# A change to a kernel

A Trainium2 kernel in raw Bass. Each change is traced through the code before it is run; then its result is given, and at the end why.

## The inputs

From the reference program:

~~~python
kernel_name = 'mk_seq_preln_d1_jaxref_r8_92c32f'
~~~

The reference program's inputs, by name, type and shape:

~~~text
L0_attn_x: float32 [16, 256, 128]
L0_attn_norm_w: float32 [128]
L0_attn_op_w: float32 [128, 128]
L0_attn_op_b: float32 [128]
L0_attn_f_in_w: float32 [514, 64]
L0_attn_f_conv_w: float32 [384, 4]
L0_attn_f_conv_b: float32 [384]
L0_attn_f_dt_bias: float32 [2]
L0_attn_f_A_log: float32 [2]
L0_attn_f_D: float32 [2]
L0_attn_f_gnorm_w: float32 [128]
L0_attn_f_outp_w: float32 [64, 128]
L0_attn_b_in_w: float32 [514, 64]
L0_attn_b_conv_w: float32 [384, 4]
L0_attn_b_conv_b: float32 [384]
L0_attn_b_dt_bias: float32 [2]
L0_attn_b_A_log: float32 [2]
L0_attn_b_D: float32 [2]
L0_attn_b_gnorm_w: float32 [128]
L0_attn_b_outp_w: float32 [64, 128]
L0_ffn_gate_w: float32 [64, 128]
L0_ffn_gate_bias: float32 [64]
L0_ffn_Wg: float32 [64, 88, 128]
L0_ffn_Wu: float32 [64, 88, 128]
L0_ffn_Wd: float32 [64, 128, 88]
L0_ffn_Sg: float32 [176, 128]
L0_ffn_Su: float32 [176, 128]
L0_ffn_Sd: float32 [128, 176]
~~~

## The kernel

This version passes the check below. Parts that the changes do not touch are left out, as marked.

~~~python
from contextlib import ExitStack
import concourse.bass as bass
from concourse import mybir
F32 = mybir.dt.float32
F32R = mybir.dt.float32r
ALU = mybir.AluOpType
ACT = mybir.ActivationFunctionType
X = mybir.AxisListType.X
P = 128
B, L, C = 16, 256, 128
T = B * L
HALF = C // 2
JT = L // P
NT = T // P
NHD = 2
HD = 64
LB = L + P
KCONV = 4
E, I, TOPK, NG, TOPG, SCALE = 64, 88, 8, 8, 4, 2.5
EPG = E // NG
SI = 2 * I
RC = E * I // P
SC = -(-SI // P)
NC = RC + SC
TB = 512
NB = T // TB
BT = TB // P
WCOLS = 3 * NC * P
WSTEP = WCOLS // (2 * B)
LAG = 3
HS = 256
PIECES = 24
EPS = 1e-5
TAPS = (((3, 2), (1, 0)), ((2, 3), (0, 1)))
LOWEST = -3.0e38
NCOL = 2 * (3 * KCONV + 3) + 7 + 4
CW, CB = (0, 15), (12, 27)
NWS = (30, 31)
NWN = 32
DCOL = (33, 34)
GN = (35, 36)
WDT = 37
ROW_DTB, ROW_ALOG, ROW_OPB, ROW_GB, NROW = 0, 4, 8, 8 + C, 8 + C + E
K_SCAN, K_TRI, NK = 0, LB, LB + NG * NG
def bidirectional_mamba_moe(nc, x_d, cols_d, rows_d, inw_d, mo_d, gwt_d, wall_d, const_d, out_d):
    decay_d = nc.dram_tensor("decay_scratch", (2 * NHD, T), F32, kind="Internal").ap()
    x2_d = nc.dram_tensor("x2_scratch", (T, C), F32, kind="Internal").ap()
    with ExitStack() as ctx:
        def sb(name, shape, dt=F32):
            return ctx.enter_context(nc.sbuf_tensor(name, shape, dt))
        def sem(name):
            return ctx.enter_context(nc.semaphore(name))
# ... lines 53 to 71 left out
        ARENA = 11850
        arena = sb("arena", [P, ARENA])
        used = [0]
        def cut(*shape):
# ... lines 76 to 82 left out
            if len(shape) == 2:
                return v.rearrange("p (a b) -> p a b", a=shape[0])
            if len(shape) == 3:
                return v.rearrange("p (a b c) -> p a b c", a=shape[0], b=shape[1])
            return v
        cols = cut(NCOL)
        mo_w = cut(2, P)
# ... lines 90 to 130 left out
        def x_block(n):
            if n in (4, 5):
                return w_stage[:, n - 4, 0:BT * C].rearrange("p (j c) -> p j c", j=BT)
            at = (n % 6) * BT
            return x_ring[:, at:at + BT, :]
        used[0] = mamba_end
        x2t = cut(BT, C)
# ... lines 138 to 186 left out
        bank = [ctx.enter_context(nc.psum_tensor(f"bank{i}", [P, 512], F32)) for i in range(8)]
# ... lines 188 to 243 left out
        x2_half = sem("x2_half")
        x2_ready = sem("x2_ready")
        x2_out = [sem(f"x2_out{i}") for i in range(2)]
        w_in = [sem(f"w_in{i}") for i in range(2)]
# ... lines 248 to 250 left out
        x2_in = sem("x2_in")
        stat2_ready = sem("stat2_ready")
        mv2_ready = sem("mv2_ready")
        rs2_half = sem("rs2_half")
# ... lines 255 to 259 left out
        x2T_copied = sem("x2T_copied")
        x3lo_ready = sem("x3lo_ready")
        logits_ready = sem("logits_ready")
        nexp_ready = sem("nexp_ready")
        route_link = sem("route_link")
        rwp_ready = sem("rwp_ready")
        rwT_ready = sem("rwT_ready")
        rwb_ready = sem("rwb_ready")
        up_ready = sem("up_ready")
        gate_ready = sem("gate_ready")
        s_ready = sem("s_ready")
        a_ready = sem("a_ready")
        hp_ready = sem("hp_ready")
        hv_ready = sem("hv_ready")
        hhi_ready = sem("hhi_ready")
        lop_ready = sem("lop_ready")
        lov_ready = sem("lov_ready")
        down_done = sem("down_done")
        ob_ready = sem("ob_ready")
        out_sent = sem("out_sent")
        block = ctx.enter_context(nc.Block())
        def sequences(eng, body):
            body(0, 0, 0)
            body(1, 0, 1)
            with eng.Fori(0, B // 2 - 2) as k:
                body(k * 2 + 2, k + 1, 0)
                body(k * 2 + 3, k + 1, 1)
            body(14, 7, 0)
            body(15, 7, 1)
        def blocks(eng, body):
            with eng.Fori(0, NB // 2 - 1) as k:
                body(k * 2, 0, True)
                body(k * 2 + 1, 1, True)
            body(NB - 2, 0, True)
            body(NB - 1, 1, False)
        def x3_bank(n):
            return 0 if isinstance(n, int) and n == 0 else 6
        def logit_bank(n):
            return 4 if isinstance(n, int) and n == 0 else 6
        def last(b, n):
            return isinstance(b, int) and b >= B - n
        def last_block(n, k):
            return isinstance(n, int) and n >= NB - k
        def barrier(eng, s):
            eng.sem_inc(s, 1)
            eng.wait_ge(s, 5)
        def bc(ap, axis, n):
            v = ap.unsqueeze(axis)
            shape = list(v.shape)
            shape[axis] = n
            return v.to_broadcast(shape)
        @block.sync
        def _(sp):
            sp.dma_start(cols, cols_d).then_inc(inw_in, 16)
            sp.dma_start(inw, inw_d).then_inc(inw_in, 16)
            x_v = x_d.rearrange("(n p) c -> p n c", p=P)
            for n in range(NB):
                if n >= 6:
                    sp.wait_ge(xproT_ready, n - 5)
                sp.dma_start(x_block(n), x_v[:, BT * n:BT * n + BT, :]).then_inc(x_all_in[n], 16)
                if n == 0:
                    sp.dma_start(scan_eye[:, :], const_d[:, K_SCAN:K_SCAN + LB]).then_inc(eye_in, 16)
                if n == 5:
                    sp.dma_start(rows[:, :], rows_d.partition_broadcast(P).rearrange("p a c -> p (a c)")).then_inc(params_in, 16)
                    sp.dma_start(mo_sb[0:HALF, :, :], mo_d).then_inc(params_in, 16)
                    sp.dma_start(gwt, gwt_d).then_inc(params_in, 16)
                    sp.dma_start(tri[:, :], const_d[:, K_TRI:NK]).then_inc(params_in, 16)
            x_seq = x_d.rearrange("(b j p) c -> p b j c", p=P, j=JT)
            x2_seq = x2_d.rearrange("(b j p) c -> p b j c", p=P, j=JT)
            def load_x(b, par):
                sp.dma_start(xt[par], x_seq[:, bass.ds(b, 1), :, :].rearrange("p o j c -> p (o j) c")).then_inc(x_in[par], 16)
            def load_decay(b, d):
                spans = (((1, 1, L - 1), (L + 1, P + 1, P - 1)), ((0, 0, P - 1), (P, 0, L - 1)))[d]
                for col, t, n in spans:
                    src = decay_d[NHD * d:NHD * d + NHD, bass.ds(b * L + t, n)].partition_broadcast(P)
                    sp.dma_start(decay[d][:, :, col:col + n], src).then_inc(decay_in[d], 16)
            x2_blk = x2_d.rearrange("(n j p) c -> p n j c", p=P, j=BT)
            def load_x2(n):
                sp.dma_start(x2t, x2_blk[:, bass.ds(n, 1), :, :].rearrange("p o j c -> p (o j) c")).then_inc(x2_in, 16)
            def load_w(b, j):
                sp.dma_start(w_stage[:, j, :], wall_d[:, bass.ds(b * (2 * WSTEP) + j * WSTEP, WSTEP)]).then_inc(w_in[j], 16)
# ... lines 341 to 352 left out
            def body(b, half, par):
                if isinstance(b, int) and b == B - 2:
                    sp.wait_ge(x2_out[0], 16)
                    sp.wait_ge(x2_out[1], 16)
                    load_x2(0)
                if not (isinstance(b, int) and b == 0):
                    for j in range(2):
                        sp.wait_ge(wlo_ready, b * 2 + j - 1)
                        load_w(b, j)
                if not last(b, 2):
                    sp.wait_ge(base_half, b * 2 + 2)
                    sp.wait_ge(u_ready, b * 2 + 2)
                    load_x(b + 2, par)
                if not last(b, 1):
                    for d in range(2):
                        sp.wait_ge(l_ready, b * 2 + d + 1)
                        load_decay(b + 1, d)
                if not (isinstance(b, int) and b == 0):
                    store_x2(b - 1, 1 - par)
            def store_x2(b, par):
                sp.wait_ge(x2_ready, b * 2 + 2)
                sp.dma_start(x2_seq[:, bass.ds(b, 1), :, :].rearrange("p o j c -> p (o j) c"), base[par]).then_inc(x2_out[par], 16)
            sequences(sp, body)
# ... lines 376 to 384 left out
            def out_body(n, par, more):
                if not last_block(n, 2):
                    sp.wait_ge(x2T_ready, n + 2)
                    sp.wait_ge(x3_ready, n * BT + 2 * BT)
                    load_x2(n + 2)
                sp.wait_ge(ob_ready, n + 3)
                sp.dma_start(out_blk[:, bass.ds(n, 1), :].rearrange("c o t -> c (o t)"), ob).then_inc(out_sent, 16)
# ... lines 392 to 394 left out
        def _(pool):
# ... lines 396 to 399 left out
            pool.memset(eps_t[:, :], EPS).then_inc(init_done, 1)
            for par in range(2):
                for part in (stack_hi, stack_lo):
                    pool.memset(part[par][0][:, 0:3].bitcast(mybir.dt.uint32), 0).then_inc(pads_ready, 1)
                    pool.memset(part[par][1][:, L - 1:L + 2].bitcast(mybir.dt.uint32), 0).then_inc(pads_ready, 1)
            pool.wait_ge(init_done, 5)
            for n in range(NB):
                pool.wait_ge(mv_ready, n * BT + BT)
                tokens = x_block(n)
                pool.tensor_tensor(tokens, tokens, bc(mv[:, n * BT:n * BT + BT, 0], 2, C), ALU.subtract).then_inc(centered, 1)
            pool.wait_ge(dt_ready, NB)
            for d, (c0, c1_) in enumerate(((0, L), (P - 1, LB - 1))):
                pool.memset(decay[d][:, :, c0:c0 + 1], 0.0).then_inc(pads_ready, 1)
                pool.memset(decay[d][:, :, c1_:c1_ + 1], 0.0).then_inc(pads_ready, 1)
            def y2(b, d):
                pool.wait_ge(y1_ready, b * 2 + d + 1)
                pool.wait_ge(silu_ready, b * 8 + 4 * d + 4)
                pool.tensor_tensor(yT[d], yT[d], szT[d], ALU.mult).then_inc(y2_ready, 1)
            def rms_factor(b):
                pool.wait_ge(msq_ready, b + 1)
                pool.tensor_tensor(rms, rms, half_neg[:, 0:2 * JT], ALU.pow).then_inc(rms_ready, 1)
            def rstd2(n):
                pool.wait_ge(mv2_ready, n * BT + BT)
                pool.tensor_tensor(rs2[:, 0, :], mv2[:, :, 1], eps_t[:, :], ALU.add).then_inc(rs2_half, 1)
                pool.wait_ge(rs2_half, n + 1)
                pool.tensor_tensor(rs2[:, 1, :], rs2[:, 0, :], half_neg[:, 0:BT], ALU.pow).then_inc(rs2_ready, 1)
            def low_part(b, j):
                pool.wait_ge(whi_ready, b * 2 + j + 1)
                at = bass.ds(b * (2 * WSTEP) + j * WSTEP, WSTEP)
                pool.tensor_tensor(w_lo[:, at], w_stage[:, j, :], w_hi[:, at].bitcast(F32), ALU.subtract).then_inc(wlo_ready, 1)
            def body(b, half, par):
                start = isinstance(b, int) and b == 0
                if not start:
                    y2(b - 1, 1)
                pool.wait_ge(base_half, b * 2 + 2)
                pool.tensor_tensor(base[par], base[par], bc(rows[:, ROW_OPB:ROW_OPB + C], 1, JT), ALU.add).then_inc(base_ready, 1)
                if isinstance(b, int) and b == B - 2:
                    rstd2(0)
                if not last(b, 2):
                    low_part(b, 0)
                if not start:
                    rms_factor(b - 1)
                if not last(b, 2):
                    low_part(b, 1)
                y2(b, 0)
            sequences(pool, body)
            y2(15, 1)
            low_part(14, 0)
            low_part(14, 1)
            rms_factor(15)
            low_part(15, 0)
            low_part(15, 1)
            pool.sem_inc(lop_ready, 2)
            pool.wait_ge(rms_ready, B)
            barrier(pool, mamba_over)
            def hidden(q, c):
                pool.wait_ge(a_ready, q + 1)
                pool.wait_ge(s_ready, q + 1)
                pool.wait_ge(lop_ready, q + 1)
                pool.tensor_tensor(h_t[c % 2][:, 0:HS], a_t[c % 2][:, 0:HS], s_t[c % 2][:, 0:HS], ALU.mult).then_inc(hp_ready, 1)
            hidden(0, 0)
            def blk(n, par, more):
                for c in range(NC):
                    q = n * NC + c
                    if more and c == 6:
                        rstd2(n + 1)
                    if more or c + 1 < NC:
                        hidden(q + 1, c + 1)
                    pool.wait_ge(hhi_ready, q + 1)
                    pool.tensor_tensor(h_lo[c % 2][:, 0:HS], h_t[c % 2][:, 0:HS], h_hi[c % 2][:, 0:HS].bitcast(F32), ALU.subtract).then_inc(lop_ready, 1)
            blocks(pool, blk)
        @block.scalar
        def _(act):
            act.wait_ge(inw_in, 32)
            act.wait_ge(init_done, 2)
            for g in range(3):
                for pair in range(2):
                    for s in range(2):
                        k = CW[1] + KCONV * g + TAPS[1][pair][s]
                        act.activation(wnat[:, 1, 2 * g + pair, HALF * s:HALF * s + HALF], inw[:, 1, 1 + g, :],
                                       ACT.Copy, scale=cols[:, k:k + 1])
# ... lines 481 to 508 left out
            def stacks(b, par):
                act.wait_ge(t_ready, b + 1)
                f, r = stack_hi[par]
                T0, T1 = bank[4][:, 0:L], bank[4][:, L:2 * L]
                act.activation(f[0:HALF, 2:2 + L], T0[0:HALF, :], ACT.Copy).then_inc(stack_ready, 1)
                act.activation(f[HALF:P, 3:3 + L], T0[HALF:P, :], ACT.Copy).then_inc(stack_ready, 1)
                act.activation(r[HALF:P, 0:L], T1[HALF:P, :], ACT.Copy).then_inc(stack_ready, 1)
                act.activation(r[0:HALF, 0:L - 1], T1[0:HALF, 1:L], ACT.Copy).then_inc(stack_ready, 1)
            def silus(b, d):
                start = isinstance(b, int) and b == 0
                if not start:
                    act.wait_ge(y1_ready, b * 2 + d - 1)
                    act.wait_ge(xtok_ready, b * 2 + d - 1)
                    act.wait_ge(g_ready, b * 2 + d - 1)
                    act.wait_ge(y2_ready, b * 2 + d - 1)
                act.wait_ge(proj_ready, b * 4 + 2 * d + 1)
                bias = cols[:, CB[d]:CB[d] + 3]
                p0, p1 = bank[2 * d], bank[2 * d + 1]
                act.activation(xT[d], p0[:, 0:L], ACT.Silu, bias=bias[:, 0:1]).then_inc(silu_ready, 1)
                act.activation(bT[d], p0[:, L:2 * L], ACT.Silu, bias=bias[:, 1:2]).then_inc(silu_ready, 1)
                act.wait_ge(proj_ready, b * 4 + 2 * d + 2)
                act.activation(cT[d], p1[:, 0:L], ACT.Silu, bias=bias[:, 2:3]).then_inc(silu_ready, 1)
                act.activation(szT[d], p1[:, L:2 * L], ACT.Silu).then_inc(silu_ready, 1)
            def squares(b, d):
                act.wait_ge(y2_ready, b * 2 + d + 1)
                if not (isinstance(b, int) and b == 0):
                    act.wait_ge(ssq_ready, b)
                act.activation(ysqT[d], yT[d], ACT.Square).then_inc(ysq_ready, 1)
            def residual(b, half, par):
                if isinstance(b, int) and b == 0:
                    act.wait_ge(norm_ready, 1)
                act.wait_ge(x_in[par], half * 16 + 16)
                if not (isinstance(b, int) and b < 2):
                    act.wait_ge(x2_out[par], half * 16)
                for j in range(JT):
                    act.activation(base[par][:, j, :], xt[par][:, j, :], ACT.Identity, bias=c2[:, bass.ds(b * JT + j, 1)],
                                   scale=c1[:, bass.ds(b * JT + j, 1)]).then_inc(base_half, 1)
            def x3_high(n, par):
                act.wait_ge(x3T_ready, n + 1)
                act.activation(x3_hi[par][:, :], bank[x3_bank(n)][:, :], ACT.Copy).then_inc(x3hi_ready, 1)
            def x2_copy(n, par):
                act.wait_ge(x2T_ready, n + 1)
                if not (isinstance(n, int) and n == 0):
                    act.wait_ge(ob_ready, n + 1)
                act.activation(x2T[par], bank[7][:, :], ACT.Copy).then_inc(x2T_copied, 1)
            def gate_exp(n):
                act.wait_ge(logits_ready, n + 1)
                act.activation(nexp, bank[logit_bank(n)][:, 0:BT * E].rearrange("p (a b) -> p a b", a=BT), ACT.Exp, scale=-1.0).then_inc(nexp_ready, 1)
            def high_part(b, j):
                act.wait_ge(w_in[j], b * 16 + 16)
                act.activation(w_hi[:, bass.ds(b * (2 * WSTEP) + j * WSTEP, WSTEP)], w_stage[:, j, :], ACT.Copy).then_inc(whi_ready, 1)
            stacks(0, 0)
            act.wait_ge(arg_ready, 1)
            act.activation(sp_arg, sp_abs, ACT.Exp, scale=-1.0).then_inc(dec_ready, 1)
            act.wait_ge(decT_ready, 1)
            act.activation(decT, bank[7][:, L:L + P], ACT.Copy).then_inc(decT_copied, 1)
            def body(b, half, par):
                start = isinstance(b, int) and b == 0
                silus(b, 0)
                if isinstance(b, int) and b == B - 1:
                    gate_exp(0)
                if not start:
                    squares(b - 1, 0)
                if not last(b, 1):
                    if not start:
                        act.wait_ge(proj_ready, b * 4)
                    stacks(b + 1, 1 - par)
                if not start:
                    squares(b - 1, 1)
                residual(b, half, par)
                if not last(b, 2):
                    high_part(b, 0)
                silus(b, 1)
                if isinstance(b, int) and b == B - 2:
                    x3_high(0, 0)
                if isinstance(b, int) and b == B - 1:
                    act.wait_ge(proj_ready, 4 * B)
                    high_part(B - 2, 0)
                    high_part(B - 2, 1)
                if not last(b, 2):
                    high_part(b, 1)
            sequences(act, body)
            squares(15, 0)
            squares(15, 1)
            high_part(15, 0)
            high_part(15, 1)
            def rw_copy(n, par):
                act.wait_ge(rwT_ready, n + 1)
                act.activation(rwb[par], bank[7][:, :], ACT.Copy).then_inc(rwb_ready, 1)
            def silu(q, c):
                act.wait_ge(gate_ready, q + 1)
                act.activation(s_t[c % 2], bank[c % 2][:, :], ACT.Silu).then_inc(s_ready, 1)
            x2_copy(0, 0)
            silu(0, 0)
            rw_copy(0, 0)
            act.wait_ge(rwb_ready, 1)
            barrier(act, mamba_over)
            def blk(n, par, more):
                for c in range(NC):
                    q = n * NC + c
                    if more:
                        if c == 12:
                            x3_high(n + 1, 1 - par)
                        if c == 13:
                            x2_copy(n + 1, 1 - par)
                        if c == 16:
                            gate_exp(n + 1)
                        if c == 42:
                            rw_copy(n + 1, 1 - par)
                    if more or c + 1 < NC:
                        silu(q + 1, c + 1)
                    act.wait_ge(hp_ready, q + 1)
                    act.wait_ge(hv_ready, q + 1)
# ... lines 622 to 625 left out
        def _(dve):
            links = [0]
            def link(ins):
                links[0] += 1
                ins.then_inc(link_v, 1)
                dve.wait_ge(link_v, links[0])
            factors = mean_rms.rearrange("p n k -> p (n k)")
            def normed(b, half, par):
                dve.wait_ge(x_in[par], half * 16 + 16)
                for j in range(JT):
                    src = bc(xt[par][:, j, :].rearrange("p (d c) -> p d c", d=2), 2, 2)
                    i = b * JT + j
                    dve.tensor_scalar(u2[:, j, :].rearrange("p (d r c) -> p d r c", d=2, r=2), src,
                                      factors[:, bass.ds(i * 2, 1)], factors[:, bass.ds(i * 2 + 1, 1)],
                                      ALU.subtract, ALU.mult).then_inc(u_ready, 1)
# ... lines 641 to 705 left out
            dve.tensor_tensor(gw_lo[:, :], gwt, gw_hi[:, :].bitcast(F32), ALU.subtract).then_inc(gw_ready, 1)
            def stack_low(b, par):
                dve.wait_ge(stack_ready, b * 4 + 4)
                fh, rh = (t[:, :].bitcast(F32) for t in stack_hi[par])
                f, r = stack_lo[par]
                T0, T1 = bank[4][:, 0:L], bank[4][:, L:2 * L]
                dve.tensor_tensor(f[0:HALF, 2:2 + L], T0[0:HALF, :], fh[0:HALF, 2:2 + L], ALU.subtract).then_inc(stacklo_ready, 1)
                dve.tensor_tensor(f[HALF:P, 3:3 + L], T0[HALF:P, :], fh[HALF:P, 3:3 + L], ALU.subtract).then_inc(stacklo_ready, 1)
                dve.tensor_tensor(r[HALF:P, 0:L], T1[HALF:P, :], rh[HALF:P, 0:L], ALU.subtract).then_inc(stacklo_ready, 1)
                dve.tensor_tensor(r[0:HALF, 0:L - 1], T1[0:HALF, 1:L], rh[0:HALF, 0:L - 1], ALU.subtract).then_inc(stacklo_ready, 1)
            def scan(b, d):
                if not (isinstance(b, int) and b == 0):
                    dve.wait_ge(y_ready, b * 2 + d - 1)
                else:
                    dve.wait_ge(pads_ready, 12)
                dve.wait_ge(decay_in[d], b * 32 + 32)
                way = slice(None, None, 1 if d == 0 else -1)
                for h in range(NHD):
                    ins = dve.tensor_tensor_scan(lmask[d][:, h, way], decay[d][:, h, way], scan_eye[:, way],
                                                 0.0, ALU.mult, ALU.add)
                ins.then_inc(l_ready, 1)
            def xdt_step(b, d):
                dve.wait_ge(xtok_ready, b * 2 + d + 1)
                if not (isinstance(b, int) and b == 0):
                    dve.wait_ge(y_ready, b * 2 + d - 1)
                dtv = dt_all.rearrange("p (b j) h -> p b j h", j=JT)[:, bass.ds(b, 1), :, NHD * d:NHD * d + NHD]
                dtv = dtv.rearrange("p o j h -> p (o j) h")
                dve.tensor_tensor(xdt[d], bank[5][:, 0:L].rearrange("p (j h c) -> p j h c", j=JT, h=NHD),
                                  bc(dtv, 3, HD), ALU.mult).then_inc(xdt_ready, 1)
            def m_step(b, d):
                dve.wait_ge(g_ready, b * 2 + d + 1)
                dve.wait_ge(l_ready, b * 2 + d + 1)
                dve.tensor_tensor(lmask[d], bc(bank[6][:, 0:LB], 1, NHD), lmask[d], ALU.mult).then_inc(m_ready, 1)
            def y1(b, d):
                dve.wait_ge(y_ready, b * 2 + d + 1)
                dve.wait_ge(silu_ready, b * 8 + 4 * d + 1)
                if not (isinstance(b, int) and b == 0):
                    dve.wait_ge(out_ready, b)
                    dve.wait_ge(ysq_ready, b * 2)
                dve.scalar_tensor_tensor(yT[d], xT[d], cols[:, DCOL[d]:DCOL[d] + 1], bank[7][:, 0:L],
                                         ALU.mult, ALU.add).then_inc(y1_ready, 1)
            def mean_square(b):
                dve.wait_ge(ssq_ready, b + 1)
                dve.wait_ge(x2_ready, b * 2)
                dve.tensor_scalar(rms, bank[7][:, L:L + 2 * JT], 1.0 / C, EPS, ALU.mult, ALU.add).then_inc(msq_ready, 1)
            def x2_step(b, par):
                dve.wait_ge(out_ready, b + 1)
                dve.wait_ge(rms_ready, b + 1)
                dve.wait_ge(base_ready, b + 1)
                for d in range(2):
                    for j in range(JT):
                        m = d * JT + j
                        dve.scalar_tensor_tensor(base[par][:, j, :], bank[4][:, m * P:m * P + P], rms[:, m:m + 1],
                                                 base[par][:, j, :], ALU.mult, ALU.add)\
                           .then_inc(x2_half if d == 0 else x2_ready, 1)
                    if d == 0:
                        dve.wait_ge(x2_half, b * 2 + 2)
            ROUTE = 34
            g8 = "p t (g e) -> p (t g) e"
            def route(n, piece):
                r = n * ROUTE
                def step(k, *ins):
                    if k > 1:
                        dve.wait_ge(route_link, r + k - 1)
                    op, *operands = ins
                    op(*operands).then_inc(route_link, 1)
                ch = choice.rearrange(g8, g=NG)
                tt, ts = dve.tensor_tensor, dve.tensor_scalar
                if piece == 0:
                    dve.wait_ge(nexp_ready, n + 1)
                    step(1, ts, choice, nexp, 1.0, None, ALU.add)
                elif piece <= BT:
# ... lines 778 to 797 left out
                elif piece in (11, 12):
                    gsv = gs.rearrange("p (t g) o -> p t (g o)", t=BT)
                    other, own = bc(gsv, 2, NG), bc(gsv, 3, NG)
                    if piece == 11:
                        step(18, tt, cmp1.rearrange("p t (g o) -> p t g o", g=NG), other, own, ALU.is_gt)
                    else:
                        step(19, tt, cmp2.rearrange("p t (g o) -> p t g o", g=NG), other, own, ALU.is_equal)
                elif piece == 13:
# ... lines 806 to 830 left out
                    step(30, ts, den, den, 1e-20, None, ALU.add)
                    step(31, dve.reciprocal, den, den)
                elif piece == 22:
                    step(32, ts, den, den, SCALE, None, ALU.mult)
                    step(33, tt, wsel, wsel, bc(den, 2, E), ALU.mult)
                elif piece == 23:
                    if not (isinstance(n, int) and n == 0):
                        dve.wait_ge(rwT_ready, n)
                    step(34, dve.tensor_copy, rwp[:, :, 0:E], wsel)
                    dve.tensor_copy(rwp[:, :, E:2 * E], wsel).then_inc(rwp_ready, 1)
            def stats2(n, t0, t1):
                if t0 == 0:
                    dve.wait_ge(x2_in, n * 16 + 16)
                for t in range(t0, t1):
                    dve.bn_stats(st2[:, t, :], x2t[:, t, :]).then_inc(stat2_ready, 1)
            def aggr2(n):
                for t in range(BT):
                    dve.bn_aggr(mv2[:, t, :], st2[:, t, :]).then_inc(mv2_ready, 1)
            def x3_step(n, t0, t1):
                if t0 == 0:
                    dve.wait_ge(rs2_ready, n + 1)
                for t in range(t0, t1):
                    dve.tensor_scalar(x3t[:, t, :], x2t[:, t, :], mv2[:, t, 0:1], rs2[:, 1, t:t + 1],
                                      ALU.subtract, ALU.mult).then_inc(x3_ready, 1)
            def x3_low(n, par):
                dve.wait_ge(x3hi_ready, n + 1)
                dve.tensor_tensor(x3_lo[par][:, :], bank[x3_bank(n)][:, :], x3_hi[par][:, :].bitcast(F32), ALU.subtract).then_inc(x3lo_ready, 1)
            stack_low(0, 0)
            normed(1, 0, 1)
            def body(b, half, par):
                start = isinstance(b, int) and b == 0
                final = isinstance(b, int) and b == B - 1
                before = isinstance(b, int) and b == B - 2
                if start:
                    stack_low(1, 1)
                scan(b, 0)
                if not start:
                    y1(b - 1, 1)
                if before:
                    stats2(0, 0, BT)
                scan(b, 1)
                if before:
                    dve.wait_ge(stat2_ready, BT)
                    aggr2(0)
                if not (start or final):
                    stack_low(b + 1, 1 - par)
                if before:
                    x3_step(0, 0, BT)
                xdt_step(b, 0)
                m_step(b, 0)
                if not start:
                    mean_square(b - 1)
                if final:
                    route(0, 0)
                    route(0, 1)
                xdt_step(b, 1)
                m_step(b, 1)
                if before:
                    x3_low(0, 0)
                if final:
                    for piece in range(2, 5):
                        route(0, piece)
                if not start:
                    x2_step(b - 1, 1 - par)
                if final:
                    for piece in range(5, 8):
                        route(0, piece)
                y1(b, 0)
                if not last(b, 2):
                    dve.wait_ge(t_ready, b + 2)
                    normed(b + 2, half + 1, par)
            sequences(dve, body)
            for piece in range(8, PIECES):
                if piece == 10:
                    y1(15, 1)
                if piece == 16:
                    mean_square(15)
                if piece == 21:
                    x2_step(15, 1)
                route(0, piece)
            dve.sem_inc(ob_ready, 2)
            dve.sem_inc(lov_ready, 2)
            dve.wait_ge(x2_ready, 2 * B)
            barrier(dve, mamba_over)
            def weigh(n, q, c, par):
                dve.wait_ge(up_ready, q + 1)
                if c % NC < RC:
                    if c % NC == 0:
                        dve.wait_ge(rwb_ready, n + 1)
                    dve.tensor_tensor(a_t[c % 2], bank[2 + c % 2][:, :], rwb[par], ALU.mult).then_inc(a_ready, 1)
                else:
                    dve.tensor_copy(a_t[c % 2], bank[2 + c % 2][:, :]).then_inc(a_ready, 1)
            def hidden(q, c):
                dve.wait_ge(a_ready, q + 1)
                dve.wait_ge(s_ready, q + 1)
                dve.wait_ge(lov_ready, q + 1)
                dve.tensor_tensor(h_t[c % 2][:, HS:TB], a_t[c % 2][:, HS:TB], s_t[c % 2][:, HS:TB], ALU.mult).then_inc(hv_ready, 1)
            weigh(0, 0, 0, 0)
            weigh(0, 1, 1, 0)
            hidden(0, 0)
            def step(n, c, par, more):
                q = n * NC + c
                if more:
                    if c in (3, 4):
                        stats2(n + 1, 2 * (c - 3), 2 * (c - 3) + 2)
                    if c == 5:
                        dve.wait_ge(stat2_ready, n * BT + 2 * BT)
                    if c in (8, 9):
                        x3_step(n + 1, 2 * (c - 8), 2 * (c - 8) + 2)
                    if c == 14:
                        x3_low(n + 1, 1 - par)
                    if 17 <= c < 17 + PIECES:
                        route(n + 1, c - 17)
                if more or c + 1 < NC:
                    hidden(q + 1, c + 1)
                if more and c == 5:
                    aggr2(n + 1)
                dve.wait_ge(hhi_ready, q + 1)
                dve.tensor_tensor(h_lo[c % 2][:, HS:TB], h_t[c % 2][:, HS:TB], h_hi[c % 2][:, HS:TB].bitcast(F32), ALU.subtract).then_inc(lov_ready, 1)
                if more or c + 2 < NC:
                    dve.wait_ge(hp_ready, q + 1)
                    if c + 2 < NC:
                        weigh(n, q + 2, c + 2, par)
                    else:
                        weigh(n + 1, q + 2, c + 2, 1 - par)
            for c in range(LAG):
                step(0, c, 0, True)
            def blk(n, par, more):
                for c in range(LAG, NC + LAG if more else NC):
                    step(n, c, par, more)
                dve.wait_ge(down_done, n * NC + NC + 2)
                dve.wait_ge(x2T_copied, n + 1)
                dve.wait_ge(out_sent, n * 16 + 16)
                dve.tensor_tensor(ob, bank[4 + par][:, :], x2T[par], ALU.add).then_inc(ob_ready, 1)
            blocks(dve, blk)
        @block.tensor
        def _(pe):
# ... lines 968 to 995 left out
            def decays_turned():
                pe.wait_ge(dec_ready, 1)
                pe.transpose(bank[7][:, L:L + P], sp_arg, ident).then_inc(decT_ready, 1)
            def tokensT(b):
                pe.wait_ge(u_ready, b * 2 + 2)
                for d in range(2):
                    for j in range(JT):
                        ins = pe.transpose(bank[4][:, d * L + j * P:d * L + j * P + P],
                                           u2[:, j, d * C:d * C + C], ident)
                ins.then_inc(t_ready, 1)
            def three(o, wk, hi, lo, first, final):
                pe.matmul(o, wk[0], hi, start=first, stop=False)
                pe.matmul(o, wk[1], hi, start=False, stop=False)
                return pe.matmul(o, wk[0], lo, start=False, stop=final)
            def proj(b, d, par):
                pe.wait_ge(stacklo_ready, b * 4 + 4)
                if not (isinstance(b, int) and b == 0):
                    pe.wait_ge(silu_ready, b * 8 + 4 * d - 4)
                elif d == 0:
                    pe.wait_ge(wplo_ready, 4)
                hi, lo = stack_hi[par][d], stack_lo[par][d]
                at_near, at_far = (2, 0) if d == 0 else (0, 2)
                for half in range(2):
                    for g in range(2):
                        w = 2 * half + g
                        o = bank[2 * d + half][:, g * L:g * L + L]
                        for k, at in ((2 * w, at_near), (2 * w + 1, at_far))[:2 if w < 3 else 1]:
                            ins = three(o, (wp_hi[:, d, k, :], wp_lo[:, d, k, :]), hi[:, at:at + L], lo[:, at:at + L],
                                        at == at_near, at == at_far or w == 3)
                    ins.then_inc(proj_ready, 1)
            def scores_of(b, d):
                pe.wait_ge(silu_ready, b * 8 + 4 * d + 3)
                if d or not (isinstance(b, int) and b == 0):
                    pe.wait_ge(m_ready, b * 2 + d)
                    pe.wait_ge(xdt_ready, b * 2 + d)
                G = bank[6]
                for j in range(JT):
                    ins = pe.transpose(bank[5][:, j * P:j * P + P], xT[d][:, j * P:j * P + P], ident)
                ins.then_inc(xtok_ready, 1)
                if d == 0:
                    pe.matmul(G[:, 0:L], bT[d][:, 0:P], cT[d][:, 0:L], start=True, stop=True)
                    ins = pe.matmul(G[:, L:LB], bT[d][:, P:L], cT[d][:, P:L], start=True, stop=True)
                else:
                    pe.matmul(G[:, 0:P], bT[d][:, 0:P], cT[d][:, 0:P], start=True, stop=True)
                    ins = pe.matmul(G[:, P:LB], bT[d][:, P:L], cT[d][:, 0:L], start=True, stop=True)
                ins.then_inc(g_ready, 1)
            def y_of(b, d):
                pe.wait_ge(m_ready, b * 2 + d + 1)
                pe.wait_ge(xdt_ready, b * 2 + d + 1)
                if d or not (isinstance(b, int) and b == 0):
                    pe.wait_ge(y1_ready, b * 2 + d)
                if not (isinstance(b, int) and b == 0):
                    pe.wait_ge(msq_ready, b)
                for h in range(NHD):
                    o = bank[7][HD * h:HD * h + HD, :]
                    m = lmask[d][:, h, :]
                    src, one, both = (0, 0, P) if d == 0 else (1, P, 0)
                    m0 = m[:, 0:L] if d == 0 else m[:, P:LB]
                    m1 = m[:, L:LB] if d == 0 else m[:, 0:P]
                    pe.matmul(o[:, one:one + P], xdt[d][:, src, h, :], m0[:, one:one + P], start=True, stop=True)
                    pe.matmul(o[:, both:both + P], xdt[d][:, src, h, :], m0[:, both:both + P], start=True, stop=False)
                    ins = pe.matmul(o[:, both:both + P], xdt[d][:, 1 - src, h, :], m1, start=False, stop=True)
                ins.then_inc(y_ready, 1)
            def out_of(b):
                pe.wait_ge(y2_ready, b * 2 + 2)
                pe.wait_ge(ysq_ready, b * 2 + 2)
                for d in range(2):
                    for j in range(JT):
                        m = d * JT + j
                        ins = pe.matmul(bank[7][:, L + m:L + m + 1], ysqT[d][:, j * P:j * P + P], ones[:, :], start=True, stop=True)
                ins.then_inc(ssq_ready, 1)
                if not (isinstance(b, int) and b == 0):
                    pe.wait_ge(x2_ready, b * 2)
                if isinstance(b, int) and b == B - 2:
                    pe.wait_ge(nexp_ready, 1)
                if not last(b, 2):
                    pe.wait_ge(stacklo_ready, b * 4 + 12)
                for d in range(2):
                    for j in range(JT):
                        m = d * JT + j
                        ins = pe.matmul(bank[4][:, m * P:m * P + P], yT[d][:, j * P:j * P + P], mo_w[:, d, :], start=True, stop=True)
                ins.then_inc(out_ready, 1)
            tokensT(0)
            decays_turned()
            def turn_x2(n):
                pe.wait_ge(x2_in, n * 16 + 16)
                if not (isinstance(n, int) and n == 0):
                    pe.wait_ge(rwb_ready, n)
                for t in range(BT):
                    ins = pe.transpose(bank[7][:, t * P:t * P + P], x2t[:, t, :], ident)
                ins.then_inc(x2T_ready, 1)
            def turn_x3(n):
                pe.wait_ge(x3_ready, n * BT + BT)
                if not (isinstance(n, int) and n == 0):
                    pe.wait_ge(nexp_ready, n)
                for t in range(BT):
                    ins = pe.transpose(bank[x3_bank(n)][:, t * P:t * P + P], x3t[:, t, :], ident)
                ins.then_inc(x3T_ready, 1)
            def logits(n, par):
                pe.wait_ge(x3lo_ready, n + 1)
                pe.wait_ge(gw_ready, 2)
                for t in range(BT):
                    o = bank[logit_bank(n)][:, t * E:t * E + E]
                    hi, lo = x3_hi[par][:, t * P:t * P + P], x3_lo[par][:, t * P:t * P + P]
                    pe.matmul(o, hi, gw_hi[:, :], start=True, stop=False)
                    pe.matmul(o, lo, gw_hi[:, :], start=False, stop=False)
                    ins = pe.matmul(o, hi, gw_lo[:, :], start=False, stop=True)
                ins.then_inc(logits_ready, 1)
            def body(b, half, par):
                start = isinstance(b, int) and b == 0
                if isinstance(b, int) and b == B - 1:
                    pe.wait_ge(x2_ready, 2 * (B - 2))
                    logits(0, 0)
                proj(b, 0, par)
                if not last(b, 1):
                    if not start:
                        pe.wait_ge(x2_ready, b * 2 - 2)
                    pe.wait_ge(stacklo_ready, b * 4 + 4)
                    tokensT(b + 1)
                if not start:
                    y_of(b - 1, 1)
                proj(b, 1, par)
                if isinstance(b, int) and b == B - 2:
                    pe.wait_ge(silu_ready, b * 8 + 4)
                    turn_x3(0)
                scores_of(b, 0)
                if not start:
                    out_of(b - 1)
                scores_of(b, 1)
                y_of(b, 0)
            sequences(pe, body)
            y_of(15, 1)
            out_of(15)
            pe.wait_ge(msq_ready, B)
            turn_x2(0)
            def w(kind, c):
                at = (kind * NC + c) * P
                return w_hi[:, at:at + P], w_lo[:, at:at + P]
            def turn_rw(n):
                pe.wait_ge(rwp_ready, n + 1)
                pe.wait_ge(x2T_copied, n + 1)
                for t in range(BT):
                    ins = pe.transpose(bank[7][:, t * P:t * P + P], rwp[:, t, :], ident)
                ins.then_inc(rwT_ready, 1)
            def gate_up(c, odd, par):
                hi, lo = x3_hi[par][:, :], x3_lo[par][:, :]
                three(bank[2 + odd][:, :], w(1, c), hi, lo, True, True).then_inc(up_ready, 1)
                three(bank[odd][:, :], w(0, c), hi, lo, True, True).then_inc(gate_ready, 1)
            pe.wait_ge(whi_ready, 2 * B)
            pe.wait_ge(wlo_ready, 2 * B)
            pe.wait_ge(silu_ready, 8 * B)
            gate_up(0, 0, 0)
            gate_up(1, 1, 0)
            turn_rw(0)
            pe.sem_inc(down_done, 2)
            pe.wait_ge(rwT_ready, 1)
            barrier(pe, mamba_over)
            pe.wait_ge(s_ready, 1)
            pe.wait_ge(a_ready, 1)
            gate_up(2, 0, 0)
            def blk(n, par, more):
                for c in range(NC):
                    q = n * NC + c
                    if more:
                        if c == 10:
                            turn_x2(n + 1)
                            turn_x3(n + 1)
                        if c == 14:
                            logits(n + 1, 1 - par)
                        if c == 40:
                            turn_rw(n + 1)
                    if more or c + LAG < NC:
                        pe.wait_ge(s_ready, q + 2)
                        pe.wait_ge(a_ready, q + 2)
                        gate_up((c + LAG) % NC, (c + LAG) % 2, par if c + LAG < NC else 1 - par)
                    if c == 0:
                        pe.wait_ge(ob_ready, n + 1)
                    pe.wait_ge(lop_ready, q + 3)
                    pe.wait_ge(lov_ready, q + 3)
                    three(bank[4 + par][:, :], w(2, c), h_hi[c % 2][:, :], h_lo[c % 2][:, :],
                          c == 0, c == NC - 1).then_inc(down_done, 1)
            blocks(pe, blk)
def kernel(**inputs):
    import numpy as np
    import concourse.bacc as bacc
    from concourse.bass_utils import run_bass_kernel_spmd as run
    a = {k: np.asarray(v) for k, v in inputs.items()}
    def at(name):
        return a["L0_attn_" + name]
    f32 = np.float32
    cols = np.zeros((P, NCOL), f32)
# ... lines 1187 to 1226 left out
    args = [nc.dram_tensor("in_" + k, v.shape, mybir.dt.from_np(v.dtype), kind="ExternalInput").ap() for k, v in arrays.items()]
    args.append(nc.dram_tensor("out_0", (C, T), F32, kind="ExternalOutput").ap())
    bidirectional_mamba_moe(nc, *args)
    r = run(nc, [{"in_" + k: v for k, v in arrays.items()}], core_ids=[0])
    return np.ascontiguousarray(r.results[0]["out_0"].T).reshape(B, L, C)
~~~

## The check

Each version is built for the chip and then run in the instruction-level simulator with its race detector on. The run must end, and the outputs must be finite and agree with the reference within bounds. A version can fail by a data race, a semaphore race, a deadlock, NaN or inf, wrong values, a read of memory that it has not written, or a refusal by the build. The simulator fills memory that was never written with NaN and refuses most reads of bytes that still belong to an earlier tile.

## Change 1, to the kernel above

~~~diff
--- before.py
+++ after.py
@@ -293,9 +293,9 @@
             body(NB - 2, 0, True)
             body(NB - 1, 1, False)
         def x3_bank(n):
+            return 4 if isinstance(n, int) and n == 0 else 6
+        def logit_bank(n):
             return 0 if isinstance(n, int) and n == 0 else 6
-        def logit_bank(n):
-            return 4 if isinstance(n, int) and n == 0 else 6
         def last(b, n):
             return isinstance(b, int) and b >= B - n
         def last_block(n, k):
@@ -433,14 +433,14 @@
                     y2(b - 1, 1)
                 pool.wait_ge(base_half, b * 2 + 2)
                 pool.tensor_tensor(base[par], base[par], bc(rows[:, ROW_OPB:ROW_OPB + C], 1, JT), ALU.add).then_inc(base_ready, 1)
-                if isinstance(b, int) and b == B - 2:
-                    rstd2(0)
                 if not last(b, 2):
                     low_part(b, 0)
                 if not start:
                     rms_factor(b - 1)
                 if not last(b, 2):
                     low_part(b, 1)
+                if isinstance(b, int) and b == B - 2:
+                    rstd2(0)
                 y2(b, 0)
             sequences(pool, body)
             y2(15, 1)
@@ -565,8 +565,6 @@
             def body(b, half, par):
                 start = isinstance(b, int) and b == 0
                 silus(b, 0)
-                if isinstance(b, int) and b == B - 1:
-                    gate_exp(0)
                 if not start:
                     squares(b - 1, 0)
                 if not last(b, 1):
@@ -576,12 +574,13 @@
                 if not start:
                     squares(b - 1, 1)
                 residual(b, half, par)
+                if isinstance(b, int) and b == B - 1:
+                    x3_high(0, 0)
                 if not last(b, 2):
                     high_part(b, 0)
                 silus(b, 1)
-                if isinstance(b, int) and b == B - 2:
-                    x3_high(0, 0)
                 if isinstance(b, int) and b == B - 1:
+                    gate_exp(0)
                     act.wait_ge(proj_ready, 4 * B)
                     high_part(B - 2, 0)
                     high_part(B - 2, 1)
@@ -864,48 +863,41 @@
                 if start:
                     stack_low(1, 1)
                 scan(b, 0)
+                if final:
+                    x3_step(0, 0, BT)
                 if not start:
                     y1(b - 1, 1)
+                scan(b, 1)
+                if not (start or final):
+                    stack_low(b + 1, 1 - par)
+                xdt_step(b, 0)
+                m_step(b, 0)
+                if final:
+                    x3_low(0, 0)
+                if not start:
+                    mean_square(b - 1)
+                xdt_step(b, 1)
+                m_step(b, 1)
+                if final:
+                    y1(b, 0)
+                if not start:
+                    x2_step(b - 1, 1 - par)
                 if before:
                     stats2(0, 0, BT)
-                scan(b, 1)
-                if before:
                     dve.wait_ge(stat2_ready, BT)
                     aggr2(0)
-                if not (start or final):
-                    stack_low(b + 1, 1 - par)
-                if before:
-                    x3_step(0, 0, BT)
-                xdt_step(b, 0)
-                m_step(b, 0)
-                if not start:
-                    mean_square(b - 1)
-                if final:
-                    route(0, 0)
-                    route(0, 1)
-                xdt_step(b, 1)
-                m_step(b, 1)
-                if before:
-                    x3_low(0, 0)
-                if final:
-                    for piece in range(2, 5):
-                        route(0, piece)
-                if not start:
-                    x2_step(b - 1, 1 - par)
-                if final:
-                    for piece in range(5, 8):
-                        route(0, piece)
-                y1(b, 0)
+                if not final:
+                    y1(b, 0)
                 if not last(b, 2):
                     dve.wait_ge(t_ready, b + 2)
                     normed(b + 2, half + 1, par)
             sequences(dve, body)
-            for piece in range(8, PIECES):
-                if piece == 10:
+            for piece in range(PIECES):
+                if piece == 2:
                     y1(15, 1)
-                if piece == 16:
+                if piece == 9:
                     mean_square(15)
-                if piece == 21:
+                if piece == 15:
                     x2_step(15, 1)
                 route(0, piece)
             dve.sem_inc(ob_ready, 2)
@@ -1067,7 +1059,7 @@
                 if not (isinstance(b, int) and b == 0):
                     pe.wait_ge(x2_ready, b * 2)
                 if isinstance(b, int) and b == B - 2:
-                    pe.wait_ge(nexp_ready, 1)
+                    pe.wait_ge(x3lo_ready, 1)
                 if not last(b, 2):
                     pe.wait_ge(stacklo_ready, b * 4 + 12)
                 for d in range(2):
@@ -1103,9 +1095,6 @@
                 ins.then_inc(logits_ready, 1)
             def body(b, half, par):
                 start = isinstance(b, int) and b == 0
-                if isinstance(b, int) and b == B - 1:
-                    pe.wait_ge(x2_ready, 2 * (B - 2))
-                    logits(0, 0)
                 proj(b, 0, par)
                 if not last(b, 1):
                     if not start:
@@ -1114,10 +1103,13 @@
                     tokensT(b + 1)
                 if not start:
                     y_of(b - 1, 1)
+                if isinstance(b, int) and b == B - 1:
+                    pe.wait_ge(x2_ready, 2 * (B - 2))
+                    turn_x3(0)
                 proj(b, 1, par)
-                if isinstance(b, int) and b == B - 2:
+                if isinstance(b, int) and b == B - 1:
                     pe.wait_ge(silu_ready, b * 8 + 4)
-                    turn_x3(0)
+                    logits(0, 0)
                 scores_of(b, 0)
                 if not start:
                     out_of(b - 1)
@@ -1144,6 +1136,7 @@
             pe.wait_ge(whi_ready, 2 * B)
             pe.wait_ge(wlo_ready, 2 * B)
             pe.wait_ge(silu_ready, 8 * B)
+            pe.wait_ge(nexp_ready, 1)
             gate_up(0, 0, 0)
             gate_up(1, 1, 0)
             turn_rw(0)
~~~

### Trace

1. Hunks, in order.
   - `x3_bank(0)` goes from 0 to 4 and `logit_bank(0)` from 4 to 0 (PSUM banks).
   - Pool `body`: at b=14, `rstd2(0)` moves behind `rms_factor(13)` and `low_part(14, 1)` is skipped there by `last(b, 2)`; it touches mv2, rs2, rs2_ready.
   - ACT `body`: `gate_exp(0)` moves from the head of b=15 to after `silus(15, 1)`; `x3_high(0, 0)` moves from b=14 to b=15 after `residual`.
   - DVE `body`: `stats2(0)`/`aggr2(0)` go to the end of b=14; `x3_step(0)` goes to b=15 after `scan(15, 0)`; `x3_low(0, 0)` goes to b=15 after `m_step(15, 0)`; `y1(15, 0)` goes before `x2_step(14)`; all `route(0, ..)` pieces go after the sequences.
   - PE `out_of(14)`: waits `x3lo_ready` 1 instead of `nexp_ready` 1.
   - PE `body`: `turn_x3(0)` at b=15 after `y_of(14, 1)`; `logits(0, 0)` at b=15 after `proj(15, 1)` and before `scores_of(15, 0)`.
   - PE tail: a new `pe.wait_ge(nexp_ready, 1)` before `gate_up(0, 0, 0)`.

2. Is bank 4 free for `turn_x3(0)`? Its last users before are `tokensT(15)` and `out_of(13)`. PE waits `x2_ready` 28; `x2_step` adds 2 per b, so 28 means b=0..13 have evacuated. `out_of(13)` itself waited `stacklo_ready` 13*4+12 = 64, so `stack_low(15)` had read the tokens, and it had waited on all four `stack_ready` increments. Bank 4 has no open reader. Closed by `pe.wait_ge(x2_ready, 2 * (B - 2))`.

3. Statistics at b=14. DVE runs `x2_step(13)`, then `stats2(0, 0, BT)`, which waits `x2_in` 16. SP issues `load_x2(0)` at the head of its body 14, after `store_x2(12)` in body 13, which needs `x2_ready` 26. That does not wait on anything from DVE's later code. `aggr2(0)` follows `stat2_ready` 4 and raises `mv2_ready` to 4.

4. Does Pool's `rstd2(0)` form a cycle in b=14? Pool first runs `rms_factor(13)` (needs `msq_ready` 14, from `mean_square(13)`), so DVE's `x2_step(13)` gets its `rms_ready` 14. Then `rstd2(0)` waits `mv2_ready` 4, which step 3 delivers before DVE's `y1(14, 0)`. Only then does Pool's `y2(14, 0)` wait for `y1_ready` 29. No cycle; `rs2_ready` reaches 1.

5. DVE in b=15, first part. `scan(15, 0)` waits `y_ready` 29 (`y_of(14, 0)`, done in PE body 14). `x3_step(0, 0, BT)` waits `rs2_ready` 1 and raises `x3_ready` to 4. `y1(14, 1)` and `scan(15, 1)` wait `y_ready` 30, from PE's `y_of(14, 1)`, which precedes `turn_x3(0)`. These all proceed.

6. ACT in b=15. `silus(15, 0)` raises `silu_ready` to 124. `squares(14, 0)` and `squares(14, 1)` need `y2_ready` 30, which needs `y1(14, 1)` from step 5. `residual(15)` needs x. `x3_high(0, 0)` needs `x3T_ready` 1 from PE's `turn_x3(0)`, which needs `x3_ready` 4. So `x3hi_ready` becomes 1. ACT is not the block here.

7. PE in b=15. Printed order after the change: `proj(15, 0)`, `y_of(14, 1)`, `turn_x3(0)`, `proj(15, 1)`, then `pe.wait_ge(silu_ready, b * 8 + 4)` = 124 (met by step 6), then `logits(0, 0)`, then `scores_of(15, 0)`. The first line of `logits` is `pe.wait_ge(x3lo_ready, n + 1)`, that is 1. Who raises `x3lo_ready`? Among the printed lines only `x3_low`, on DVE.

8. Where is `x3_low(0, 0)` on DVE? After `scan(15, 1)` the code issues `xdt_step(15, 0)`, `m_step(15, 0)`, and only then `if final: x3_low(0, 0)`. The first wait of `xdt_step` is `dve.wait_ge(xtok_ready, b * 2 + d + 1)` = 31.

9. Can `xtok_ready` already be 31? It rises by one per `scores_of` call, from `ins.then_inc(xtok_ready, 1)`. Bodies 0..14 make 2 calls each, so 30. The 31st is `scores_of(15, 0)`, which PE issues after `logits(0, 0)`. `m_step(15, 0)` similarly waits `g_ready` 31 from the same call. No `sem_inc` on `xtok_ready`, `g_ready` or `x3lo_ready` is printed outside these.

10. Is the wait order really in program order on each engine? A `wait_ge` sits in each engine's own instruction stream; the sequencer does not run past it to later instructions' waits and semaphore updates. The Trainium skill says VectorE is strict FIFO, and that TensorE's only reordering is LDWEIGHTS pulled ahead of in-flight MATMULs, not transposes or semaphore increments. So PE stops at `x3lo_ready` >= 1, holding back `scores_of(15, 0)`, while DVE stops at `xtok_ready` >= 31, holding back `x3_low(0, 0)`. This is a closed cycle on every schedule.

11. Did the former code have that cycle? There `x3_low(0, 0)` ran in body 14 while `logits(0, 0)` ran at the head of body 15, and b=14's PE did not wait on it before `scores_of(14, ..)`. So the new placement makes it.

12. Remaining places. `logits(0, 0)` in bank 0: the `silu_ready` 124 wait means ACT has read bank 0 of `proj(15, 0)`. `out_of(14)` waiting `x3lo_ready` is redundant behind `logits`. The new `nexp_ready` wait keeps `gate_up(0, 0, 0)` behind the read of bank 0, as the `whi_ready` 32 wait ahead of it already does; ACT's `gate_exp(0)` follows `silus(15, 1)`, whose wait for `proj_ready` 64 is met by `proj(15, 1)` ahead of `logits(0, 0)`, and would not cycle by itself. The lines cut inside `route` and the arena cuts do not bear on step 10. No unordered access earlier than the stall was found among the printed lines.

13. Forecast: the riskiest-looking move, bank 4 for the x3 transposes, is ordered. The certain fault is the PE/DVE cycle in b=15: `logits(0, 0)` waits for `x3_low(0, 0)`, which sits behind `xdt_step(15, 0)`, which waits for `scores_of(15, 0)` behind `logits(0, 0)`. The run hangs in the last sequence.

Verdict before the run: it deadlocks (chance of passing: 2 in 100).

### Result

The version deadlocked.

~~~text
DeadlockException: Deadlock detected!
simulate(): machine quiescent with 7 timeline(s) still parked — deadlock:
  Core 0: DVE waits for PE, PE waits for DVE.
  The program has branches, so an instruction said to be still to come may never run.
  Core 0: DVE is stuck at I-4257 (EventSemaphore, just before kernel.py:732): xtok_ready (Sem150) is 30 and must be >= 31. PE I-7442 (Matmult, kernel.py:1025) would add 1, but comes 15 instructions after I-7425, where PE is stuck; 1 more instruction would add to it.
  Core 0: PE is stuck at I-7425 (EventSemaphore, just before kernel.py:1092): x3lo_ready (Sem184) is 0 and must be >= 1. DVE I-4263 (TensorTensor, kernel.py:856) would add 1, but comes 4 instructions after I-4257, where DVE is stuck; 3 more instructions would add to it.
  Core 0: SP is stuck at I-253 (DMACopy, kernel.py:340): wlo_ready (Sem172) is 28 and must be >= 29. PL I-517 (TensorTensor, kernel.py:429) would add 1, but comes 5 instructions after I-509, where PL is stuck; 3 more instructions would add to it.
  Core 0: ACT is stuck at I-2292 (Activation, kernel.py:556): logits_ready (Sem185) is 0 and must be >= 1. PE I-7437 (Matmult, kernel.py:1094) would add 1, but comes 12 instructions after I-7425, where PE is stuck; 3 more instructions would add to it.
  Core 0: PL is stuck at I-509 (TensorTensor, kernel.py:420): msq_ready (Sem161) is 14 and must be >= 15. DVE I-4266 (TensorScalarPtr, kernel.py:749) would add 1, but comes 6 instructions after I-4257, where DVE is stuck; 1 more instruction would add to it.
~~~

## Trying a fix

Step 10 found this fault: PE at `x3lo_ready` 0 of 1 holds back `xtok_ready` 31, while DVE at 30 of 31 holds back `x3_low(0, 0)`. The repair must issue `scores_of(15, 0)` before `logits(0, 0)`; this keeps the changed DVE order.

~~~diff
--- before.py
+++ after.py
@@ -1108,8 +1108,8 @@
                     turn_x3(0)
                 proj(b, 1, par)
+                scores_of(b, 0)
                 if isinstance(b, int) and b == B - 1:
                     pe.wait_ge(silu_ready, b * 8 + 4)
                     logits(0, 0)
-                scores_of(b, 0)
                 if not start:
                     out_of(b - 1)
~~~

`scores_of(15, 0)` needs nothing from `x3_low`, so DVE passes `xdt_step` and `m_step` and frees `logits(0, 0)`. The logits still precede `out_of(14)`, and bank 0 stays free until `gate_up`, behind `nexp_ready`. No later cycle shows in the printed waits through the tail. The remaining risk is an arena overlap in left-out lines, exposed by the later routing; it looks small. Chance of passing: 87 in 100.

The patched version passed the check.

The pass confirms that issuing `scores_of(15, 0)` first cures the cycle, and no arena overlap showed; the patched version was not run on a chip. No semaphore or wait is added. The patch gives up issuing the block 0 logits ahead of `scores_of(15, 0)`; they still come ahead of `scores_of(15, 1)`, and the rest of the change stands. The sentence of the try that the repair must issue `scores_of(15, 0)` before `logits(0, 0)` is too strong: DVE's order could be mended instead, with `x3_low(0, 0)` ahead of `xdt_step(15, 0)`.

## Why change 1 failed

The deciding rule shows in the messages, where each missing increment comes after the instruction at which its engine is stuck: a `wait_ge` holds every later instruction in that engine's stream. The Trainium skill adds that VectorE is strict FIFO and that TensorE pulls only LDWEIGHTS ahead. Before the change, `x3_low(0, 0)` in body 14 preceded `logits(0, 0)` at the head of body 15. A chip would hang too: the Trainium skill lists unsatisfiable semaphore waits as a cause of hangs.

The trace in hindsight. The forecast was right, and steps 7 to 9 decided it. Recounted, `x2_ready` 28, `stacklo_ready` 64, `silu_ready` 124, and `y_ready` 29 and 30 agree with the code. One detail of step 6 is false: `squares(14, 0)` waits for `y2_ready` 29, and only `squares(14, 1)` waits for 30; the forecast does not rest on it. ACT parked at `logits_ready` confirms that it had passed `x3_high(0, 0)`. The pass of the patched version supports step 2 on bank 4 and step 12 on bank 0, in the simulator only. The verdict rested on no left-out line; step 12 only set the cut lines of `route` and the arena aside.

To carry over. When a producer or a consumer stage is moved on its engine, list each engine's waits in program order around both stages, and check that no wait ahead of the producer depends, directly or through a further engine, on work that the consumer's engine issues behind the consumer's wait.
